# A change to a kernel

A Trainium2 kernel in raw Bass. Each change is traced through the code before it is run; then its result is given, and at the end why.

## The kernel

This version passes the check below. Parts that the changes do not touch are left out, as marked.

~~~python
import concourse.bass as bass
from concourse import mybir
from contextlib import ExitStack
INPUTS = ['x', 'src', 'dst', 'edge_attr_3', 'L0_gnn_W1', 'L0_gnn_b1', 'L0_gnn_W2',
          'L0_mix_Wq', 'L0_mix_Wk', 'L0_mix_Wv', 'L0_mix_Wo', 'L0_mix_bo', 'L0_mix_ln1_g', 'L0_mix_ln1_b',
          'L0_mix_W1', 'L0_mix_b1', 'L0_mix_W2', 'L0_mix_b2', 'L0_mix_ln2_g', 'L0_mix_ln2_b',
          'L0_ffn_gate_w', 'L0_ffn_gate_b', 'L0_ffn_w1', 'L0_ffn_b1', 'L0_ffn_w2', 'L0_ffn_b2',
          'L0_ffn_gamma', 'L0_ffn_beta']
def build(nc, x, src, dst, edge_attr, gnn_W1, gnn_b1, gnn_W2,
          Wq, Wk, Wv, Wo, bo, ln1_g, ln1_b, W1, b1, W2, b2, ln2_g, ln2_b,
          gate_w, gate_b, ew1, eb1, ew2, eb2, gamma, beta, out):
    f32, f32r, bf16, i32 = mybir.dt.float32, mybir.dt.float32r, mybir.dt.bfloat16, mybir.dt.int32
    ALU, ACT, AX = mybir.AluOpType, mybir.ActivationFunctionType, mybir.AxisListType
    ds = bass.ds
    N, D = x.shape
    T = 125
    NT = N // T
    GT = 5
    NG = NT // GT
    KD = D // 128
    L = Wq.shape[0]
    H, DH = 8, D // 8
    FF = W1.shape[2]
    NF = FF // 128
    SCALE = DH ** -0.25
# ... lines 26 to 29 left out
    ET = 125
    ST = 4
    SE = ST * ET
    NS = E // SE
    EP = 100
    EC = NS // EP
    NPAIR = NS + NT - 1
# ... lines 37 to 42 left out
    NE, F = ew1.shape[0], ew1.shape[2]
    NFE = F // 128
    SL = 128
    SPLIT = ((0, 112), (112, T))
    MT = (2 * N + NE * (SL - 1)) // SL
# ... lines 48 to 52 left out
    attr_d = dram("attr_d", (NPAIR, ST * 9, ET), bf16)
    brow_d = dram("brow_d", (L, 3, D), bf16)
    erow_d = dram("erow_d", (NE, 3, D), bf16)
    zn_d = dram("zn_d", (N, D), f32)
    nT_d = dram("nT_d", (NG, 128, KD * (GT * T + 1)), f32)
    y_d = [dram(f"y{i}_d", (N + SL, D), f32) for i in range(2)]
    with ExitStack() as ctx:
        def sb(name, shape, dt=f32):
            return ctx.enter_context(nc.sbuf_tensor(name, shape, dt))
# ... lines 62 to 66 left out
        def sem(name):
            return ctx.enter_context(nc.semaphore(name))
        X = sb("X", [T, NT * D])
        agg = sb("agg", [T, NT * D])
        ident = sb("ident", [128, 128])
        identb = sb("identb", [128, 128], bf16)
        ones = sb("ones", [128, 128])
        onesb = sb("onesb", [128, 128], bf16)
# ... lines 75 to 92 stand in the diff
        TTW = GT * T + 1
        TT = sb("TT", [128, KD, TTW])
        TTQ = sb("TTQ", [128, KD, TTW])
        TTQ_flat = TTQ[:, :, :].rearrange("p k n -> p (k n)")
        xT_all = TTQ_flat[:, 0:2 * KD * 128].rearrange("p (i k n) -> p i k n", i=2, n=128)
        QT = sb("QT", [128, KD, GT * T])
# ... lines 99 to 105 stand in the diff
        std5 = sb("std5", [T, GT])
        mvA = sb("mvA", [T, NT, 2])
        stdA = sb("stdA", [T, NT])
        rstd_t = sb("rstd_t", [T, NT])
        shift_t = sb("shift_t", [T, NT])
        st5b = sb("st5b", [T, GT, 6])
        mv5b = sb("mv5b", [T, GT, 2])
# ... lines 113 to 119 stand in the diff
        pm = sb("pm", [128, KD])
        nb = sb("nb", [128, 2, KD])
        cdiff = sb("cdiff", [128, 2, KD])
        corr = sb("corr", [128, 2, 2, KD])
        rk = sb("rk", [128, KD])
# ... lines 125 to 131 stand in the diff
        inv_row = over("inv_row", [T, 2, NT, SL], bf16)
        G = sb("G", [ET, PG * ST, D])
        z = sb("z", [ET, 2, 2 * D])
        zr = sb("zr", [ET, PG, 2, 2 * D], f32r)
        router = over("router", [T, NT * NE * 4 + NE + 2 * GT * NE], f32)
        zl = sb("zl", [ET, 2, 2 * D], f32r)
        onehot = sb("onehot", [ET, PG, ST, T], f32r)
        aT = sb("aT", [128, PG, ET], bf16)
# ... lines 140 to 145 left out
        tile_i = sb("tile_i", [PQ, EC], i32)
# ... lines 147 to 150 left out
        rounds_i = sb("rounds_i", [1, 1], i32)
# ... lines 152 to 155 left out
        SC = hid[:, :, :].rearrange("p f n -> p (f n)")
        dst_tiles = eT[0:EP, :, :].rearrange("p k n -> p (k n)")[:, 0:EC * SE].bitcast(i32)
# ... lines 158 to 197 left out
        gam_s = sb("gam_s", [128, D])
# ... lines 199 to 203 left out
        at_i, row_i = (sb(n, [T, 2 * NT], i32) for n in ("at_i", "row_i"))
        at_b, row_b = (sb(n, [T, 2 * NT], bf16) for n in ("at_b", "row_b"))
        slot_t = sb("slot_t", [SL, MT])
        slot_tok = sb("slot_tok", [SL, MT], i32)
        slot_row = sb("slot_row", [SL, MT], i32)
        slot_w = sb("slot_w", [SL, MT])
# ... lines 210 to 218 left out
        w1t = sb("w1t", [T, NT])
        w2t = sb("w2t", [T, NT])
        e21 = sb("e21", [T, NT])
        NTE, GTE = NT * NE, GT * NE
        sel12 = router[:, 0:2 * NTE]
        mask, counted = router[:, 2 * NTE:3 * NTE], router[:, 3 * NTE:4 * NTE + NE]
# ... lines 225 to 231 stand in the diff
        te = sb("te", [T, NE])
        ce = sb("ce", [T, NE])
        ste = sb("ste", [T, NE])
        onee = sb("onee", [T, NT])
        ejf = sb("ejf", [1, MT])
        ej_row = sb("ej_row", [1, MT], i32)
        ej_hits, ej_sum, ej_col = sb("ej_hits", [XB, NE]), sb("ej_sum", [XB, 1]), sb("ej_col", [XB, 1], i32)
        te_i, te_s = (sb(n, [T, NE], i32) for n in ("te_i", "te_s"))
# ... lines 240 to 253 stand in the diff
        W2_rows = rows_of(W2_s[:, :, :].rearrange("p f d -> p (f d)"))
        XN_B = (es, W2_rows, es, W2_rows, es)
        X_B = (V_rows, W1_rows, qe, G[:, 0:GT, :], hn)
        YB = ((es, qe), (hn, G[:, 0:GT, :]), (V_rows, W1_rows),
              (rows_of(SC), W2_rows), (rows_of(SC, GT * D), rows_of(SC, 2 * GT * D)))
        chosen = agg[:, 0:NT * MT].bitcast(bf16).rearrange("p (k t m) -> p k t m", k=2, m=MT)
        weighed = agg[:, NT * MT:4 * NT * MT].bitcast(bf16).rearrange("p (k t j m) -> p k t j m", k=2, t=NT, m=MT)
        browf, browr = (M_s[0:L + NE, i, :] for i in range(2))
        PROW = (es, qe)
        x_in = [sem(f"x_in{i}") for i in range(NG)]
        gw_in, par_in, dst_in, br_in, late_in = sem("gw_in"), sem("par_in"), sem("dst_in"), sem("br_in"), sem("late_in")
        consts, cdep, wparts_done, ws_done, wT_T, wT_cp = (sem(n) for n in ("consts", "cdep", "wparts_done", "ws_done", "wT_T", "wT_cp"))
        brp_done, brow_out, brow_z = sem("brp_done"), sem("brow_out"), sem("brow_z")
        bo_in, bo_scaled = sem("bo_in"), sem("bo_scaled")
        pid_done, r_mask = sem("pid_done"), sem("r_mask")
        pstat, paggr, p_mv, pstd, prstd = (sem(n) for n in ("pstat", "paggr", "p_mv", "pstd", "prstd"))
        w4_in = sem("w4_in")
        p_out = [sem(f"p_out{i}") for i in range(2)]
        xn_out, zn_out = sem("xn_out"), sem("zn_out")
        zmade = sem("zmade")
        base_step, bc_ready = sem("base_step"), sem("bc_ready")
        t_step, t_idx, rows_in, t_cast, t_T, t_cp, a_split, rounds_done = (sem(n) for n in (
            "t_step", "t_idx", "rows_in", "t_cast", "t_T", "t_cp", "a_split", "rounds_done"))
        a_out = [sem(f"a_out{i}") for i in range(AB)]
        st_ready, e_done, z_done, r_done, lo_done, oh_done, s_done, acc_done = (sem(n) for n in (
            "st_ready", "e_done", "z_done", "r_done", "lo_done", "oh_done", "s_done", "acc_done"))
        g_in = [sem(f"g_in{i}") for i in range(PG * ST)]
        at_in = [sem(f"at_in{i}") for i in range(PG)]
        settle_pool, settle_pe = (sem(f"settle_{n}") for n in ("pool", "pe"))
        ring_full, ring_act, row_full, row_dve = (sem(n) for n in ("ring_full", "ring_act", "row_full", "row_dve"))
        hn_done = sem("hn_done")
        wA_in, wQ_in, wF_in = sem("wA_in"), sem("wQ_in"), sem("wF_in")
        a_stat, a_aggr, a_mv, a_std, a_rstd = (sem(n) for n in ("a_stat", "a_aggr", "a_mv", "a_std", "a_rstd"))
        a_shift = sem("a_shift")
        b_stat, b_aggr, b_std, b_rstd = (sem(n) for n in ("b_stat", "b_aggr", "b_std", "b_rstd"))
        l_init, k_max, nb_done, cd_done, corr_done = (sem(n) for n in (
            "l_init", "k_max", "nb_done", "cd_done", "corr_done"))
        cn_done, rk_done, key_summed = sem("cn_done"), sem("rk_done"), sem("key_summed")
        nT_out, nT_in = [sem(f"nT_out{i}") for i in range(2)], sem("nT_in")
        q_max, q_exp, q_sum, q_rec, q_norm = (sem(n) for n in ("q_max", "q_exp", "q_sum", "q_rec", "q_norm"))
        edges_done, x_added, zn_made = sem("edges_done"), sem("x_added"), sem("zn_made")
        c_ss, c_nrm, c_rn, c_y, c_stat, c_aggr, c_std, c_rstd = (sem(n) for n in (
            "c_ss", "c_nrm", "c_rn", "c_y", "c_stat", "c_aggr", "c_std", "c_rstd"))
        r_step, r_e21, r_exp, r_rank, r_pos, r_split, r_half = (sem(n) for n in (
# ... lines 298 to 308 stand in the diff
        TT_PIECES = (slice(0, PAD), slice(PAD + 1, TTW))
        def tile(buf, t, n=1):
            return buf[:, ds(t * D, n * D)]
        LNU = 2 * KD
        RP = ((0, 2), (2, 3), (3, 5))
        NRP = len(RP)
# ... lines 315 to 323 left out
        RING_C, ROW_C = RING_A + L * RING_L, ROW_A + L * ROW_L
        RING_E, ROW_E = RING_C + 3 * NRP * NG, ROW_C + (NRP + 1) * NG
        ring_x = [RING_C + 2 * NRP * g + NRP * max(g - 2, 0) for g in range(NG)]
        ring_agg = [u + NRP for u in ring_x]
        ring_z = [ring_agg[g + 2] + NRP if g + 2 < NG else RING_E - NRP * (NG - g) for g in range(NG)]
# ... lines 329 to 391 left out
        def dve_low(ge, s):
            for k in range(2):
                nc.vector.wait_ge(r_done, ge * 2 + (k + 1))
                nc.vector.scalar_tensor_tensor(zl[:, k, :], z[:, k, :], 0.0, zr[:, s, k, :].bitcast(f32), ALU.max, ALU.subtract).then_inc(lo_done, 1)
        def dve_acc(ge, reg):
# ... lines 397 to 399 left out
            nc.vector.tensor_tensor(part, sum_bank[0:T, 0:D], part, ALU.add).then_inc(acc_done, 1)
# ... lines 401 to 407 left out
        def dve_edges(e, ge, group, s, first=False, last=False):
# ... lines 409 to 412 left out
            for k in range(2):
# ... lines 414 to 416 left out
                nc.vector.tensor_tensor(z[:, k, :], edge_bank[k][0:ET, :],
                                        G[:, ST * s + 2 * k:ST * s + 2 * k + 2, :].rearrange("p j d -> p (j d)"),
                                        ALU.add).then_inc(z_done, 1)
# ... lines 420 to 424 left out
        def pool_edges(r):
            def group(e, ge, s):
                nc.gpsimd.tensor_copy(stage[s][:, :], src_T[:, ds(e * (PG * ST), PG * ST)]).then_inc(st_ready, 1)
# ... lines 428 to 430 left out
                for j in range(PG * ST):
# ... lines 432 to 435 left out
                    nc.gpsimd.indirect_dma_start(G[:, j, :], None, P_d[:, :],
                                                 bass.IndirectOffsetOnAxis(ap=stage[s][:, j:j + 1], axis=0)).then_inc(g_in[j], 16)
# ... lines 438 to 440 left out
        def sp_attr(ge, e, s, first=False):
            if not first:
                nc.sync.wait_ge(e_done, ge * 2 - 2)
            nc.sync.dma_start(aT[0:3 * ST * 9, s, :], attr_d[ds(e, 1)].to_broadcast([3, ST * 9, ET])).then_inc(at_in[s], 16)
        def dve_tables_a(r):
# ... lines 446 to 450 left out
            if not isinstance(r, int):
                nc.vector.tensor_scalar(pid[:, :], pid[:, :], float(NPAIR), None, ALU.add).then_inc(pid_done, 1)
                nc.vector.wait_ge(pid_done, r)
            for c in range(EC):
                step(nc.vector.tensor_scalar(junk, cum[:, :], pid[:, c:c + 1], None, ALU.is_le, ALU.add, accum_out=tile_f[:, c:c + 1]))
                step(nc.vector.scalar_tensor_tensor(junk, cum[:, :], pid[:, c:c + 1], dg[:, :], ALU.is_le, ALU.mult,
                                                    accum_out=gsum[:, c:c + 1]))
# ... lines 458 to 461 left out
            nc.vector.tensor_tensor(spread_b, ident[0:PQ, 0:PQ].unsqueeze(1).to_broadcast([PQ, EC, PQ]),
                                    blkc[:, :].unsqueeze(2).to_broadcast([PQ, EC, PQ]), ALU.mult).then_inc(t_cast, 1)
        def dve_tables_b(r):
            nc.vector.wait_ge(rows_in, r * (3 * EC * 16) + 3 * EC * 16)
            nc.vector.tensor_copy(src_rows, src_rows.bitcast(i32)).then_inc(t_cast, 1)
            nc.vector.tensor_tensor(dst_rows.rearrange("p (c e) -> p c e", e=SE),
                                    dst_rows.bitcast(i32).rearrange("p (c e) -> p c e", e=SE),
                                    blk125[:, :].unsqueeze(2).to_broadcast([PQ, EC, SE]), ALU.subtract).then_inc(t_cast, 1)
# ... lines 470 to 543 left out
        def _(sp):
# ... lines 545 to 559 left out
            def load(dst_ap, src_ap, s):
                sp.dma_start(dst_ap, src_ap).then_inc(s, 16)
# ... lines 562 to 597 left out
            sp.dma_start(bo8[:, :], bo.rearrange("l d -> (l d)").unsqueeze(0).to_broadcast([128, L * D])).then_inc(bo_in, 16)
# ... lines 599 to 606 left out
            sp.wait_ge(zmade, 2)
# ... lines 608 to 612 left out
            sp.dma_start(erow_d, bparts[L:L + NE, :, :]).then_inc(eb_out, 16)
            sp.wait_ge(brow_out, 16)
            sp.wait_ge(brow_z, 1)
            for l in range(L):
                sp.dma_start(brow[0:3, l * D:(l + 1) * D], brow_d[l]).then_inc(brow_out, 16)
            sp.dma_start(gw_s[:, :, :], gate_w.rearrange("(k p) e -> p k e", p=128)).then_inc(late_in, 16)
            sp.dma_start(gb_s[:, :], gate_b.unsqueeze(0).to_broadcast([T, NE])).then_inc(late_in, 16)
            sp.dma_start(gam_s[:, :], gamma.unsqueeze(0).to_broadcast([128, D])).then_inc(late_in, 16)
# ... lines 621 to 634 left out
            def load_rows(to, rows, g, done):
                for a, b in SPLIT:
                    sp.dma_start(to[a:b, :, :], rows[g * GT * T:(g + 1) * GT * T, :].rearrange("(t p) d -> p t d", p=T)[a:b]).then_inc(done, 16)
            def load_normalised_T(g):
                sp.dma_start(TTQ_flat, nT_d[g]).then_inc(nT_in, 16)
            for l in range(L):
# ... lines 641 to 643 left out
                for g in range(NG):
# ... lines 645 to 650 left out
                    if g == NG - 2:
                        sp.wait_ge(ring_full, ring_k(l, g) + 4)
# ... lines 653 to 683 left out
            sp.wait_ge(ring_full, ring_p(L - 1, NG - 1) + 2 * NF)
            load_rows(X_B[1], x, 1, x_in[1])
            sp.wait_ge(row_full, ROW_C)
            load_rows(XN_B[1], xn_d, 1, rows_back[1])
            more_rounds(sp, rounds, sp_tables, lambda r: attr_group(r * NEG, 0), lambda e, ge: attr_group(ge, e),
                        lambda r: attr_group(r * NEG + (NEG - 1), NEG - 1))
            load_rows(X_B[2], x, 2, x_in[2])
            load_rows(X_B[4], x, 4, x_in[4])
            sp.wait_ge(ring_full, ring_x[0] + NRP)
            load_rows(XN_B[2], xn_d, 2, rows_back[2])
            sp.wait_ge(edges_done, 1)
            load_rows(X_B[3], x, 3, x_in[3])
            for i in range(2):
                sp.dma_start(y_d[i][N:N + SL, :], gam_s[:, :]).then_inc(y_out, 16)
            sp.wait_ge(ring_full, ring_x[1] + NRP)
            load_rows(XN_B[3], xn_d, 3, rows_back[3])
            sp.wait_ge(ring_full, ring_x[2] + NRP)
            load_rows(XN_B[4], xn_d, 4, rows_back[4])
            def keep_rows(g):
                sp.wait_ge(zn_made, g * GT + GT)
                for a, b in SPLIT:
                    sp.dma_start(zn_d[g * GT * T:(g + 1) * GT * T, :].rearrange("(t p) d -> p t d", p=T)[a:b],
                                 agg[a:b, g * GT * D:(g + 1) * GT * D].rearrange("p (t d) -> p t d", d=D)).then_inc(zn_out, 16)
                for a, b in SPLIT:
                    sp.dma_start(y_d[0][g * GT * T:(g + 1) * GT * T, :].rearrange("(t p) d -> p t d", p=T)[a:b],
                                 agg[a:b, g * GT * D:(g + 1) * GT * D].rearrange("p (t d) -> p t d", d=D)).then_inc(y_out, 16)
            for g in range(NG):
                keep_rows(g)
            def expert_tile(m, s, first=False):
# ... lines 713 to 736 stand in the diff
                    for a, b in SPLIT:
                        sp.dma_start(out[(g * GT + j) * T + a:(g * GT + j) * T + b, :], YB[g][0][a:b, j, :]).then_inc(out_done, 16)
            sp.wait_ge(out_done, NT * 32)
        @block.gpsimd
        def _(pool):
            for t, v in ((ident, 0.0), (identb, 0.0), (headmask, 1.0), (tri, 1.0)):
# ... lines 743 to 745 left out
            pool.memset(epsc[:, :], EPS).then_inc(consts, 1)
# ... lines 747 to 768 left out
            pool.iota(thr2[:, :], [[NPAIR, ROUNDS]], base=0, channel_multiplier=0, allow_small_or_imprecise_dtypes=True).then_inc(consts, 1)
            pool.iota(jt[:, :], [[1, MT]], base=0, channel_multiplier=0, allow_small_or_imprecise_dtypes=True).then_inc(consts, 1)
            pool.iota(pid[:, :], [[PQ, EC]], base=0, channel_multiplier=1, allow_small_or_imprecise_dtypes=True).then_inc(consts, 1)
            pool.memset(brow[:, :], 0.0).then_inc(brow_z, 1)
            pool.memset(aT[:, :, :], 1.0).then_inc(zmade, 1)
            pool.memset(agg[:, :], 0.0).then_inc(consts, 1)
            pool.memset(zeros[:, :], 0.0).then_inc(zmade, 1)
# ... lines 776 to 779 left out
            for q in range(4):
                for j in range(3):
                    for h in range(KD):
# ... lines 783 to 785 left out
                        pool.tensor_copy(WS[:, h, q, 3 * ST * 9 + j:3 * ST * 9 + j + 1], wparts[:, j, h, EA:EA + 1]).then_inc(ws_done, 1)
# ... lines 787 to 791 left out
            def gathers(e):
                for j in range(PG * ST):
                    if j % 2 == 0:
                        pool.wait_ge(z_done, e * (2 * PG) + j // 2 + 1)
                    at = e * PG * ST + j
                    pool.indirect_dma_start(G[:, j, :], None, P_d[:, :],
                                            bass.IndirectOffsetOnAxis(ap=src_T[:, at:at + 1], axis=0)).then_inc(g_in[j], 16)
            rounds = round_count(pool)
            for e in range(NEG):
                gathers(e)
                if e == 0:
                    pool.wait_ge(bo_in, 16)
                    pool.tensor_scalar(bo8[:, :], bo8[:, :], 1.0 / H, None, ALU.mult).then_inc(bo_scaled, 1)
# ... lines 805 to 807 left out
                pool_attr(r)
                pool.wait_ge(t_cp, pool.snap(r * 5 + 5))
                pool.sem_inc(settle_pool, 1)
            more_rounds(pool, rounds, pool_tables, pool_edges, None, lambda r: None)
            for g in range(NG):
                part = tile(X, g * GT, GT).rearrange("p (j d) -> p j d", d=D)
# ... lines 814 to 839 stand in the diff
                add_rows(m)
        @block.scalar
        def _(act):
            act.sem_inc(ring_act, 1)
            def std(to, var, s):
                act.activation(to, var, ACT.Sqrt, bias=epsc[0:T, :]).then_inc(s, 1)
            def features(u, loc, gain, shift, to=TT):
                for pc, (a, b) in enumerate(PC):
                    for k in range(KD):
                        i = KD * pc + k
                        act.wait_ge(ring_full, u + i + 1)
                        act.activation(to[:, k, TT_PIECES[pc]], RING[(loc + i) % 3][:, 0:(b - a) * T], ACT.Identity,
                                       bias=shift(k), scale=gain(k)).then_inc(ring_act, 1)
            def copy_tile(u, loc, to, w, parts=128):
                act.wait_ge(ring_full, u + 1)
                act.activation(to, RING[loc % 3][0:parts, 0:256].rearrange("p (k n) -> p k n", k=KD)[:, :, 0:w], ACT.Copy).then_inc(ring_act, 1)
            act.wait_ge(consts, 20)
            def input_std(g):
                act.wait_ge(p_mv, g + 1)
                std(stdA[:, g * GT:(g + 1) * GT], mvA[:, g * GT:(g + 1) * GT, 1], pstd)
            def deviations(a, b, kept):
                act.wait_ge(a_mv, kept)
                std(stdA[:, a * GT:b * GT], mvA[:, a * GT:b * GT, 1], a_std)
# ... lines 863 to 876 left out
            act.activation(W1T[:, :, :].rearrange("p k d -> p (k d)"), bank[6][:, :], ACT.Copy).then_inc(wT_cp, 1)
            for i in range(2):
                act.wait_ge(wT_T, 2 + i)
                act.activation(W2T[:, 2 * i:2 * i + 2, :].rearrange("p k d -> p (k d)"), bank[7 if i == 0 else 5][:, :], ACT.Copy).then_inc(wT_cp, 1)
            for g in range(NG):
                for i, (a, b) in enumerate(RP):
                    u = NRP * g + i
                    act.wait_ge(ring_full, u + 1)
# ... lines 885 to 894 left out
            act.activation(Wst[:, :], bank[3][:, :].bitcast(bf16), ACT.Copy).then_inc(wT_cp, 1)
            act_tables(0)
            with nc.allow_non_contiguous_dma(reason="short vectors to columns"):
                act.dma_start(b1_all[:, :].rearrange("p (h j) -> p h j", j=2), eb1.rearrange("e (h p j) -> p (e h) j", p=128, j=2)).then_inc(b1_in, 16)
# ... lines 899 to 908 left out
            for l in range(L):
# ... lines 910 to 912 left out
                def first_rows(g, js):
                    for j in js:
                        n = g * GT + j
                        act.activation(NORM[g % 2][:, j, :], tile(X, n), ACT.Identity, bias=shift_t[:, n:n + 1],
                                       scale=rstd_t[:, n:n + 1]).then_inc(hn_done, 1)
                def q_softmax(g):
                    act.wait_ge(row_dve, row_q(l, g) + NRP + 1)
                    act.activation(qe[:, :, :], qe[:, :, :], ACT.Exp, scale=SCALE).then_inc(q_exp, 1)
# ... lines 921 to 923 left out
                def queries_T(g):
                    u = ring_qT(l, g)
                    for i, (a, b) in enumerate(RP):
                        act.wait_ge(ring_full, u + i + 1)
                        act.activation(QT[:, :, a * T:b * T], RING[(u + i - RING_A) % 3][:, 0:KD * (b - a) * T].rearrange("p (k n) -> p k n", k=KD),
                                       ACT.Copy).then_inc(ring_act, 1)
                for g in range(NG):
                    u0, q0 = ring_k(l, g), l * (2 * NG) + g * 2
                    for pc, (a, b) in enumerate(PC):
                        act.wait_ge(cd_done, q0 + pc + 1)
                        act.activation(corr[:, g % 2, pc, :], cdiff[:, pc, :], ACT.Exp).then_inc(corr_done, 1)
                        for h in range(KD):
                            act.activation(eT[:, h, a * T:b * T], RING[(u0 + 2 * pc + h - RING_A) % 3][:, 0:(b - a) * T], ACT.Exp,
                                           bias=nb[:, pc, h:h + 1], scale=SCALE,
                                           accum_out=piece_sum[:, g % 2, pc, h:h + 1]).then_inc(ring_act, 1)
# ... lines 939 to 954 left out
                    for i, (a, b) in enumerate(RP):
                        u = ring_k(l, g + 1) - NRP + i
                        act.wait_ge(ring_full, u + 1)
# ... lines 958 to 964 left out
                act.wait_ge(ring_full, uM + 1)
                for k in range(KD):
                    ins = act.activation(ctxF[:, k, :], RING[(uM - RING_A) % 3][:, k * D:k * D + D], ACT.Identity,
                                         bias=ln_col(l, 1, k), scale=ln_col(l, 0, k))
# ... lines 969 to 978 left out
                for g in range(NG):
                    u0, e0 = ring_p(l, g), step_p(l, g)
                    for f in range(NF):
                        for pc, (a, b) in enumerate(PC):
                            u = u0 + 2 * f + pc
                            act.wait_ge(ring_full, u + 1)
                            act.activation(hid[:, f, a * T:b * T], RING[(u - RING_A) % 3][:, 0:(b - a) * T], ACT.Gelu,
                                           bias=b1_s[:, l * NF + f:l * NF + f + 1]).then_inc(ring_act, 1)
# ... lines 987 to 1005 left out
            def pairs_T(u, to):
                for i, (a, b) in enumerate(RP):
                    act.wait_ge(ring_full, u + i + 1)
# ... lines 1009 to 1012 left out
            def lengths(g):
                for i, (a, b) in enumerate(RP):
                    act.wait_ge(row_dve, row_out[g] + i + 2)
                    for j in range(a, b):
                        act.activation(sqj[:, j, :], HLB[g % 2][:, j, :], ACT.Square, accum_out=ss[:, j:j + 1]).then_inc(c_ss, 1)
                act.wait_ge(c_ss, g * GT + GT)
                act.activation(nrm[:, :], ss[:, :], ACT.Sqrt).then_inc(c_nrm, 1)
            pairs_T(ring_agg[0], TT)
            for g in range(NG):
# ... lines 1022 to 1028 left out
                act.wait_ge(c_aggr, g * GT + GT)
                std(std5[:, :], mv5[:, :, 1], c_std)
# ... lines 1031 to 1034 left out
            act.activation(inv_tile[:, :, :, 0:MT].rearrange("p k t m -> p (k t) m"), chosen[:, :, :, :].rearrange("p k t m -> p (k t) m"),
                           ACT.Copy, scale=tok_p[:, :]).then_inc(r_half, 1)
            def slots_T(u, s):
                act.wait_ge(ring_full, u + 1)
                act.activation(xT[s][:, :, :], RING[0][:, 0:KD * SL].rearrange("p (k n) -> p k n", k=KD), ACT.Copy).then_inc(ring_act, 1)
            def hidden(u, s):
                act.wait_ge(ring_full, u + 1)
                for c in range(NFE):
                    ins = act.activation(hT[s % 2][:, c, :], RING[1 + s % 2][:, c * SL:(c + 1) * SL], ACT.Relu, bias=b1e[s][:, c:c + 1])
                ins.then_inc(ring_act, 1)
            def expert_tile(m, s, last=False):
                u = m * 2 + (RING_E + 1)
                if not last:
                    slots_T(u, (s + 1) % 2)
                hidden(u + (0 if last else 1), s)
            slots_T(RING_E, 0)
            hidden(RING_E + 1, 0)
            slots_T(RING_E + 2, 1)
            for i in range(MT // XB - 1):
                for t in range(XB):
# ... lines 1055 to 1063 stand in the diff
            pe.sem_inc(cn_done, 1)
            pe.wait_ge(consts, 20)
            pe.wait_ge(gw_in, 32)
            for k in range(KD):
                for h in range(KD):
                    ins = pe.transpose(bank[6][:, 256 * k + 128 * h:256 * k + 128 * h + 128], gW1[:, h, 128 * k:128 * k + 128], ident[:, :])
            ins.then_inc(wT_T, 1)
# ... lines 1071 to 1104 left out
            def normalised_T(n, u, rows):
                for pc, (a, b) in enumerate(PC):
                    for k in range(KD):
# ... lines 1108 to 1112 left out
                        ins.then_inc(ring_full, 1)
            SETS = 2 * NG
            pe.wait_ge(wT_cp, 3)
            for g in range(NG):
                for i, (a, b) in enumerate(RP):
# ... lines 1118 to 1123 left out
                    ins.then_inc(ring_full, 1)
# ... lines 1125 to 1137 left out
            for l in range(L):
# ... lines 1139 to 1142 left out
                def queries_T(g):
                    pe.wait_ge(q_norm, l * NG + g + 1)
                    for i, (a, b) in enumerate(RP):
# ... lines 1146 to 1150 left out
                        ins.then_inc(ring_full, 1)
# ... lines 1152 to 1169 left out
                for g in range(NG):
                    u0, uT = ring_k(l, g), ring_k(l, g + 1) - NRP
                    pe.wait_ge(ring_act, u0 + 1)
                    for pc, (a, b) in enumerate(PC):
                        for h in range(KD):
# ... lines 1175 to 1182 left out
                            ins.then_inc(ring_full, 1)
# ... lines 1184 to 1191 left out
                    for i, (a, b) in enumerate(RP):
# ... lines 1193 to 1198 left out
                        ins.then_inc(ring_full, 1)
# ... lines 1200 to 1208 left out
                ins.then_inc(ring_full, 1)
# ... lines 1210 to 1218 left out
                for h in range(KD):
                    pe.matmul(row_of(rM + NRP + 1 + h)[:, 0:D], ctxT[:, h, :], Wo_s[:, h, :], start=True, stop=True).then_inc(row_full, 1)
# ... lines 1221 to 1232 left out
                for g in range(NG):
# ... lines 1234 to 1236 left out
                    for f in range(NF):
                        part = slice(128 * f, 128 * f + 128)
                        for pc, (a, b) in enumerate(PC):
# ... lines 1240 to 1245 left out
                            ins.then_inc(ring_full, 1)
# ... lines 1247 to 1267 left out
            def pairs_T(u, rows):
                for i, (a, b) in enumerate(RP):
# ... lines 1270 to 1274 left out
                    ins.then_inc(ring_full, 1)
            def graph_T(g):
                pe.wait_ge(rows_back[g], 32)
# ... lines 1278 to 1290 left out
            pe.wait_ge(acc_done, pe.snap(rounds * NPAIR + 1))
# ... lines 1292 to 1327 left out
            for n, (k, a, b) in enumerate(INV_PARTS):
                pe.wait_ge(inv_cp, 2 + n + 1)
                for t in range(a, b):
                    ins = pe.matmul(RING[2][:, 0:2 * MT], inv_row[:, k, t, :], inv_tile[:, k, t, :], start=k == 0 and t == 0,
                                    stop=k == 1 and t == NT - 1)
                if b == NT:
                    ins.then_inc(inv_done, 1)
            def slots_T(mi, s):
                pe.wait_ge(xs_in[s], mi * 16 + 16)
                for k in range(KD):
# ... lines 1338 to 1351 stand in the diff
                pe.matmul(ROW[s % 2][:, 0:D], onesb[:, :], b2e[s], start=False, stop=True).then_inc(row_full, 1)
            def expert_tile(m, mi, s, first=False, last=False):
# ... lines 1354 to 1360 stand in the diff
                if not first:
                    pe.wait_ge(ring_act, u + 1)
                    down(m - 1, mi - (s == 0), (s - 1) % XB)
            pe.wait_ge(ring_act, RING_E + 1)
            slots_T(0, 0)
            expert_tile(0, 0, 0, first=True)
            def slot_weights(k):
                pe.wait_ge(w_made, 3 * k + 3)
                for t in range(NT):
                    ins = pe.matmul(bank[1][:, 0:3 * MT], inv_row[:, k, t, :], weighed[:, k, t, :, :].rearrange("p j m -> p (j m)"),
# ... lines 1371 to 1373 left out
            pe.wait_ge(ring_act, RING_E + 4)
            expert_tile(1, 0, 1)
            slot_weights(1)
            for m in range(2, XB + 1):
                expert_tile(m, m // XB, m % XB)
            with pe.Fori(1, MT // XB - 1) as i:
                for t in range(XB):
                    s = (1 + t) % XB
                    expert_tile(i * XB + (1 + t), i + (1 + t) // XB, s)
            for m in range(MT - XB + 1, MT):
                expert_tile(m, m // XB, m % XB, last=m == MT - 1)
            pe.wait_ge(ring_act, 2 * MT + RING_E + 1)
            down(MT - 1, (MT - 1) // XB, (MT - 1) % XB)
        @block.vector
        def _(dve):
# ... lines 1389 to 1398 left out
            def aggregate(s_stat, s_aggr, n, st, mv):
                for j in range(GT):
                    dve.wait_ge(s_stat, n + j + 1)
                    dve.bn_aggr(mv[:, j, :], st[:, j, :]).then_inc(s_aggr, 1)
            def stats(rows, s_stat, s_aggr, n, st, mv):
                for j in range(GT):
                    dve.bn_stats(st[:, j, :], rows(j)).then_inc(s_stat, 1)
                aggregate(s_stat, s_aggr, n, st, mv)
            def keep_stats(g, n, s_aggr, s_mv):
                dve.wait_ge(s_aggr, n + GT)
                dve.tensor_copy(mvA[:, ds(g * GT, GT), :], mv5[:, :, :]).then_inc(s_mv, 1)
# ... lines 1410 to 1413 left out
            def input_rows(g):
# ... lines 1415 to 1417 left out
                for n in range(g * GT, (g + 1) * GT):
                    dve.tensor_scalar(tile(X, n), tile(X, n), mvA[:, n:n + 1, 0], rstd_t[:, n:n + 1], ALU.subtract, ALU.mult).then_inc(hn_done, 1)
# ... lines 1420 to 1423 left out
            def edge_tiles():
# ... lines 1425 to 1432 left out
                dve.tensor_tensor(spread, ident[0:EP, 0:EP].unsqueeze(1).to_broadcast([EP, 2 * EC, EP]),
                                  hlb[:, :].unsqueeze(2).to_broadcast([EP, 2 * EC, EP]), ALU.mult).then_inc(bc_ready, 1)
            def attr_weights():
# ... lines 1436 to 1441 left out
                dve.tensor_tensor(w4r[:, :, :], w4[:, :, :], wparts[:, 0, :, :], ALU.subtract).then_inc(wparts_done, 1)
# ... lines 1443 to 1445 left out
                dve.tensor_tensor(wparts[:, 2, :, :], w4r[:, :, :], wparts[:, 1, :, :], ALU.subtract).then_inc(wparts_done, 1)
            def bias_rows():
# ... lines 1448 to 1450 left out
                dve.tensor_tensor(browr[:, :], browf[:, :], bparts[:, 0, :], ALU.subtract).then_inc(brp_done, 1)
# ... lines 1452 to 1454 left out
                dve.tensor_tensor(bparts[:, 2, :], browr[:, :], bparts[:, 1, :], ALU.subtract).then_inc(brp_done, 1)
# ... lines 1456 to 1469 left out
            def normalised(g, rows=hn, js=range(GT)):
                for j in js:
                    dve.tensor_scalar(rows[:, j, :], tile(X, g * GT + j), mvA[:, ds(g * GT + j, 1), 0], rstd_t[:, ds(g * GT + j, 1)],
                                      ALU.subtract, ALU.mult).then_inc(hn_done, 1)
            def inverse_std(a, b, n):
# ... lines 1475 to 1477 left out
                dve.scalar_tensor_tensor(shift_t[:, a * GT:b * GT], mvA[:, a * GT:b * GT, 0], -1.0, rstd_t[:, a * GT:b * GT],
                                         ALU.mult, ALU.mult).then_inc(a_shift, 1)
# ... lines 1480 to 1696 left out
            def rows_sum(g):
# ... lines 1698 to 1704 left out
                for j in range(GT):
                    part = tile(X, g * GT + j)
                    dve.scalar_tensor_tensor(part, rows[:, j, :], rn[:, j:j + 1], part, ALU.mult, ALU.add).then_inc(c_y, 1)
                dve.wait_ge(c_y, g * GT + GT)
                stats(lambda j: tile(X, g * GT + j), c_stat, c_aggr, g * GT, st5, mv5)
            def experts_input(g):
                dve.wait_ge(c_std, g + 1)
                dve.reciprocal(rs5b[:, :], std5[:, :]).then_inc(c_rstd, 1)
                dve.wait_ge(c_rstd, g + 1)
                for j in range(GT):
                    dve.tensor_scalar(tile(agg, g * GT + j), tile(X, g * GT + j), mv5[:, j, 0:1], rs5b[:, j:j + 1],
                                      ALU.subtract, ALU.mult).then_inc(zn_made, 1)
            def logits(g):
                r = row_gate[g]
                dve.wait_ge(row_full, r + 1)
                dve.tensor_tensor(LG[:, g * GTE:(g + 1) * GTE].rearrange("p (t e) -> p t e", e=NE),
                                  ROW[(r - ROW_A) % 2][0:T, 0:GTE].rearrange("p (t e) -> p t e", e=NE),
                                  gb_s[:, :].unsqueeze(1).to_broadcast([T, GT, NE]), ALU.add).then_inc(row_dve, 1)
            def top_two(g):
# ... lines 1724 to 1739 left out
                for t in range(g * GT, (g + 1) * GT):
                    add = dve.tensor_tensor(counted[:, (t + 1) * NE:(t + 2) * NE], counted[:, t * NE:(t + 1) * NE],
# ... lines 1742 to 1744 left out
                add.then_inc(r_mask, 1)
# ... lines 1746 to 1757 left out
            dve.tensor_tensor(e21[:, :], m2[:, :], m1[:, :], ALU.subtract).then_inc(r_e21, 1)
# ... lines 1759 to 1781 left out
            dve.tensor_tensor(chosen[:, :, :, :].rearrange("p k t m -> p (k t) m"), iota_s[:, 0:MT].unsqueeze(1).to_broadcast([T, 2 * NT, MT]),
                              at_b[:, :].unsqueeze(2).to_broadcast([T, 2 * NT, MT]), ALU.is_equal).then_inc(r_split, 1)
            dve.wait_ge(r_split, 3)
            for k in range(2):
                dve.tensor_tensor(inv_tile[:, k, :, MT:2 * MT], chosen[:, k, :, :], tok_t[:, :].unsqueeze(2).to_broadcast([T, NT, MT]),
                                  ALU.mult).then_inc(inv_cp, 1)
# ... lines 1788 to 1792 left out
            dve.scalar_tensor_tensor(slot_tok[:, :], slot_t[:, :], float(T), RING[2][:, 0:MT], ALU.mult, ALU.add).then_inc(inv_done, 1)
            dve.tensor_scalar(slot_t[:, :], slot_t[:, :], 0.0, spare_row[:, :], ALU.is_equal, ALU.mult).then_inc(row_made, 1)
# ... lines 1795 to 1797 left out
            then(dve.tensor_tensor(w2t[:, :], w1t[:, :], e21[:, :], ALU.mult))
            for k, w in enumerate((w1t, w2t)):
                then(dve.tensor_copy(wpart[:, k, 0, :], w[:, :]))
                then(dve.tensor_tensor(wrest[:, k, :], w[:, :], wpart[:, k, 0, :], ALU.subtract))
                then(dve.tensor_copy(wpart[:, k, 1, :], wrest[:, k, :]))
                then(dve.tensor_tensor(wpart[:, k, 2, :], wrest[:, k, :], wpart[:, k, 1, :], ALU.subtract))
                for j in range(3):
                    dve.tensor_tensor(weighed[:, k, :, j, :], chosen[:, k, :, :],
                                      wpart[:, k, j, :].unsqueeze(2).to_broadcast([T, NT, MT]), ALU.mult).then_inc(w_made, 1)
            dve.wait_ge(row_made, 1)
            dve.wait_ge(inv_done, 3)
            dve.tensor_tensor(slot_row[:, :], slot_tok[:, :], slot_t[:, :], ALU.add).then_inc(row_made, 1)
            then(dve.tensor_tensor(ejc, ce[0:1, :].unsqueeze(1).to_broadcast([1, MT, NE]),
                                   jt[0:1, :].unsqueeze(2).to_broadcast([1, MT, NE]), ALU.is_le))
            then(dve.tensor_reduce(ejf[:, :], ejc, AX.X, ALU.add))
            dve.tensor_scalar(ej_row[:, :], ejf[:, :], float(NE - 1), None, ALU.min).then_inc(ej_done, 1)
            dve.wait_ge(w_slots, 2)
            then(dve.tensor_copy(slot_w[:, :], bank[1][:, 0:MT]))
            for j in (1, 2):
                then(dve.tensor_tensor(slot_w[:, :], bank[1][:, j * MT:(j + 1) * MT], slot_w[:, :], ALU.add))
            for m in range(MT):
                dve.wait_ge(row_full, m + (ROW_E + 1))
                if m >= 2:
                    dve.wait_ge(sum_out[m % 2], m // 2 * 16)
                dve.tensor_scalar(yo[m % 2][:, :], ROW[m % 2][:, 0:D], slot_w[:, m:m + 1], None, ALU.mult).then_inc(row_dve, 1)
# ... lines 1823 to 1841 stand in the diff
            measure(0)
            for g in range(NG):
                if g + 1 < NG:
                    measure(g + 1)
                finish(g)
def kernel(**inputs):
# ... lines 1848 to 1860 left out
~~~

## The check

Each version is built for the chip and then run in the instruction-level simulator with its race detector on. The run must end, and the outputs must be finite and agree with the reference within bounds. A version can fail by a data race, a semaphore race, a deadlock, NaN or inf, wrong values, a read of memory that it has not written, or a refusal by the build. The simulator fills memory that was never written with NaN and refuses most reads of bytes that still belong to an earlier tile.

## Change 1, to the kernel above

~~~diff
--- before.py
+++ after.py
@@ -75,18 +75,23 @@
         iota_n = sb("iota_n", [128, T])
         headmask = sb("headmask", [128, 128])
         epsc = sb("epsc", [128, 1])
-        Wq_s, Wk_s, Wv_s, Wo_s = (sb(f"W{n}_s", [128, KD, D]) for n in "qkvo")
+        W_att = sb("W_att", [128, 4 * KD * D])
+        Wq_s, Wk_s, Wv_s, Wo_s = (W_att[:, i * KD * D:(i + 1) * KD * D].rearrange("p (k d) -> p k d", d=D) for i in range(4))
         W1_s = sb("W1_s", [128, KD, FF])
         W2_s = sb("W2_s", [128, NF, D])
         lnp = sb("lnp", [128, L * 8])
         b1_s = sb("b1_s", [128, L * NF])
+        XB, XS = 8, 4
         brow = sb("brow", [128, L * D], bf16)
-        bo8 = sb("bo8", [128, L * D])
-        W1T = sb("W1T", [128, KD, D])
-        W2T = sb("W2T", [128, 2 * KD, D])
-        Wst = sb("Wst", [128, 4 * D], bf16)
-        hn = sb("hn", [T, GT, D])
-        es = sb("es", [T, GT, D])
+        W_out = sb("W_out", [128, (L + 2 * KD) * D])
+        bo8 = W_out[:, 0:L * D]
+        M_s, ctxS = (W_out[:, (L + i * KD) * D:(L + (i + 1) * KD) * D].rearrange("p (k d) -> p k d", d=D) for i in range(2))
+        W_gnn = sb("W_gnn", [128, (3 * KD + 2) * D])
+        W1T = W_gnn[:, 0:KD * D].rearrange("p (k d) -> p k d", d=D)
+        W2T = W_gnn[:, KD * D:3 * KD * D].rearrange("p (k d) -> p k d", d=D)
+        Wst = W_gnn[:, 3 * KD * D:(3 * KD + 2) * D].bitcast(bf16)
+        hn_es = sb("hn_es", [128, 2 * GT * D])
+        hn, es = (hn_es[0:T, i * GT * D:(i + 1) * GT * D].rearrange("p (j d) -> p j d", d=D) for i in range(2))
         qe = sb("qe", [T, GT, D])
         inv_tile = over("inv_tile", [T, 2, NT, 2 * MT], bf16)
         PAD = PC[0][1] * T
@@ -99,7 +104,6 @@
         hn2 = sb("hn2", [T, GT, D])
         eT = sb("eT", [128, KD, GT * T])
         hid = sb("hid", [128, NF, GT * T])
-        M_s = sb("M_s", [128, KD, D])
         b1_all = sb("b1_all", [128, NE * NFE])
         st5 = sb("st5", [T, GT, 6])
         mv5 = sb("mv5", [T, GT, 2])
@@ -113,7 +117,6 @@
         std5b = sb("std5b", [T, GT])
         rs5b = sb("rs5b", [T, GT])
         rs5 = sb("rs5", [T, GT])
-        ctxS = sb("ctxS", [128, KD, D])
         key_sum = sb("key_sum", [128, KD])
         piece_sum = sb("piece_sum", [128, 2, 2, KD])
         ctxT = sb("ctxT", [128, KD, 128])
@@ -125,7 +128,8 @@
         qm = sb("qm", [T, GT, H])
         qs = sb("qs", [T, GT, H])
         qr = sb("qr", [T, GT, H])
-        src_T = sb("src_T", [ET, NPAIR * ST], i32)
+        src_TB = sb("src_TB", [128, NPAIR * ST], i32)
+        src_T, b2x = src_TB[0:ET, :], src_TB[:, 0:(XB - L) * D // 2].bitcast(bf16)
         dst_T = sb("dst_T", [ET, NPAIR * ST])
         blk_row = sb("blk_row", [1, NPAIR], i32)
         stage = [sb(f"stage{i}", [ET, PG * ST], i32) for i in range(2)]
@@ -225,7 +229,6 @@
         lg2, rtmp = (router[:, 4 * NTE + NE + GTE * i:4 * NTE + NE + GTE * (i + 1)] for i in range(2))
         eT_flat = eT[:, :, :].rearrange("p k n -> p (k n)")
         chosen_at, slotp = eT_flat[0:T, 0:2 * NTE], eT_flat[0:T, 2 * NTE:3 * NTE]
-        XB = 4
         INV_PARTS = ((0, 0, NT), (1, 0, 15), (1, 15, NT))
         jt = sb("jt", [T, MT])
         ejc = eT_flat[0:1, 0:MT * NE].rearrange("p (m e) -> p m e", e=NE)
@@ -240,14 +243,17 @@
         posf = sb("posf", [T, 2 * NT])
         pos = sb("pos", [T, 2 * NT], i32)
         W1e = [W1_s[:, :, F * i:F * i + F] for i in range(2)] + [
-            SC[:, KD * F * i:KD * F * (i + 1)].rearrange("p (k f) -> p k f", f=F) for i in range(2)]
+            SC[:, KD * F * i:KD * F * (i + 1)].rearrange("p (k f) -> p k f", f=F) for i in range(2)] + [
+            buf[:, 0:KD * F].rearrange("p (k f) -> p k f", f=F) for buf in (hn_es, W_att, W_out, W_gnn)]
         W2e = [W2_s[:, NFE * i:NFE * i + NFE, :] for i in range(2)] + [
-            SC[:, 2 * KD * F + NFE * D * i:2 * KD * F + NFE * D * (i + 1)].rearrange("p (c d) -> p c d", d=D) for i in range(2)]
+            SC[:, 2 * KD * F + NFE * D * i:2 * KD * F + NFE * D * (i + 1)].rearrange("p (c d) -> p c d", d=D) for i in range(2)] + [
+            buf[:, KD * F:KD * F + NFE * D].rearrange("p (c d) -> p c d", d=D) for buf in (hn_es, W_att, W_out, W_gnn)]
         b1e = [sb(f"b1e{i}", [128, NFE]) for i in range(XB)]
-        b2e = [brow[:, D * i:D * i + D] for i in range(XB)]
+        b2e = [brow[:, D * i:D * i + D] for i in range(L)] + [b2x[:, D * i:D * i + D] for i in range(XB - L)]
         xs = [TTQ_flat[:, (KD + i) * D:(KD + i) * D + D] for i in range(2)] + [TT[:, i, 0:D] for i in range(2)]
         xT = [xT_all[:, i, :, :] for i in range(2)]
         hT = [QT[:, i, 0:NFE * SL].rearrange("p (c n) -> p c n", n=SL) for i in range(2)]
+        tot, neg, sqs = (sb(n, [T, 2, GT]) for n in ("tot", "neg", "sqs"))
         yo = [sb("yo0", [128, D])[:, :], eT[:, 1, D:2 * D]]
         rows_of = lambda flat, at=0: flat[0:T, at:at + GT * D].rearrange("p (j d) -> p j d", d=D)
         W1_rows = rows_of(W1_s[:, :, :].rearrange("p k f -> p (k f)"))
@@ -298,11 +304,13 @@
             "r_step", "r_e21", "r_exp", "r_rank", "r_pos", "r_split", "r_half"))
         xb_done, ej_done, inv_done, inv_cp = sem("xb_done"), sem("ej_done"), sem("inv_done"), sem("inv_cp")
         b1_in, eb_out = sem("b1_in"), sem("eb_out")
-        xs_in, w1_in, w2_in = ([sem(f"{n}_in{i}") for i in range(XB)] for n in ("xs", "w1", "w2"))
+        xs_in = [sem(f"xs_in{i}") for i in range(XS)]
+        w_in = [sem(f"w_in{i}") for i in range(XB)]
         y_out, row_made, w_made, w_slots, y_sum = (sem(n) for n in ("y_out", "row_made", "w_made", "w_slots", "y_sum"))
         sum_out = [sem(f"sum_out{i}") for i in range(2)]
         rows_back = [sem(f"rows_back{g}") for g in range(NG)]
         f_n, out_done = sem("f_n"), sem("out_done")
+        y_mean = sem("y_mean")
         def tt_cols(j):
             at = j * T + (j >= PC[0][1])
             return slice(at, at + T)
@@ -713,24 +721,31 @@
                 ex = sp.value_load(ej_col[m:m + 1, 0:1] if first else ej_row[0:1, ds(m, 1)], min_val=0, max_val=NE - 1)
                 if not first:
                     sp.wait_ge(row_dve, m + (ROW_E + 2 - XB))
-                load(W1e[s], ew1[ds(ex, 1)].rearrange("o (k p) f -> p (o k) f", p=128), w1_in[s])
-                load(b1e[s][:, :], b1_all[:, ds(ex * NFE, NFE)], w1_in[s])
-                load(W2e[s].rearrange("p (h j) d -> p h (j d)", j=2), ew2[ds(ex, 1)].rearrange("o (h p j) d -> p (o h) (j d)", p=128, j=2), w2_in[s])
-                load(b2e[s][0:3, :], erow_d[ds(ex, 1)].rearrange("o r d -> (o r) d"), w2_in[s])
+                load(W1e[s], ew1[ds(ex, 1)].rearrange("o (k p) f -> p (o k) f", p=128), w_in[s])
+                load(b1e[s][:, :], b1_all[:, ds(ex * NFE, NFE)], w_in[s])
+                load(W2e[s].rearrange("p (h j) d -> p h (j d)", j=2), ew2[ds(ex, 1)].rearrange("o (h p j) d -> p (o h) (j d)", p=128, j=2), w_in[s])
+                load(b2e[s][0:3, :], erow_d[ds(ex, 1)].rearrange("o r d -> (o r) d"), w_in[s])
             sp.wait_ge(b1_in, 16)
             sp.wait_ge(eb_out, 16)
             sp.wait_ge(ej_done, 1)
             for s in range(XB):
+                if s == L:
+                    sp.wait_ge(zmade, 3)
+                if s == 6:
+                    sp.wait_ge(xs_in[0], 16)
                 expert_tile(s, s, first=True)
             sp.wait_ge(ej_done, 2)
             with sp.Fori(1, MT // XB) as i:
                 for s in range(XB):
                     expert_tile(i * XB + s, s)
+            def load_sum(g, i):
+                load_rows(YB[g][i], y_d[i], g, rows_back[g])
             for i in range(2):
                 sp.wait_ge(sum_out[i], MT // 2 * 16)
-            for g in range(NG):
+                load_sum(0, i)
+            for g in range(1, NG):
                 for i in range(2):
-                    load_rows(YB[g][i], y_d[i], g, rows_back[g])
+                    load_sum(g, i)
             for g in range(NG):
                 for j in range(GT):
                     sp.wait_ge(f_n, g * (2 * GT) + GT + j + 1)
@@ -814,26 +829,27 @@
                 pool.wait_ge(x_in[g], 64)
                 pool.wait_ge(row_dve, row_f2(L - 1, g) + NRP + 1)
                 pool.tensor_tensor(part, part, X_B[g][:, :, :], ALU.add).then_inc(x_added, 1)
+            pool.memset(b2x, 0.0).then_inc(zmade, 1)
             pool.wait_ge(inv_done, 3)
             pool.wait_ge(late_in, 64)
             def slot_rows(m):
-                if m >= XB:
-                    pool.wait_ge(ring_full, RING_E + 1 + max(2 * (m - XB) - (m > XB + 1), 0))
-                pool.indirect_dma_start(xs[m % XB], None, zn_d[:, :],
-                                        bass.IndirectOffsetOnAxis(ap=slot_tok[:, m:m + 1], axis=0)).then_inc(xs_in[m % XB], 16)
+                if m >= XS:
+                    pool.wait_ge(ring_full, RING_E + 1 + max(2 * (m - XS) - (m > XS + 1), 0))
+                pool.indirect_dma_start(xs[m % XS], None, zn_d[:, :],
+                                        bass.IndirectOffsetOnAxis(ap=slot_tok[:, m:m + 1], axis=0)).then_inc(xs_in[m % XS], 16)
             def add_rows(m):
                 pool.wait_ge(row_dve, m + (ROW_E + 2))
                 if m >= 2:
                     pool.wait_ge(sum_out[m % 2], m // 2 * 16)
                 pool.indirect_dma_start(y_d[m % 2][:, :], bass.IndirectOffsetOnAxis(ap=slot_row[:, m:m + 1], axis=0), yo[m % 2][:, :], None,
                                         compute_op=ALU.add).then_inc(sum_out[m % 2], 16)
-            for m in range(XB):
+            for m in range(XS):
                 slot_rows(m)
             pool.wait_ge(row_made, 2)
             pool.wait_ge(y_out, 2 * NG * 32 + 32)
             for m in range(MT):
-                if m + XB < MT:
-                    slot_rows(m + XB)
+                if m + XS < MT:
+                    slot_rows(m + XS)
                 if m % 8 == 4 and m // 8 < NG:
                     part = tile(X, m // 8 * GT, GT).rearrange("p (t d) -> p t d", d=D)
                     pool.tensor_tensor(part, part, bet_s[0:T, :].unsqueeze(1).to_broadcast([T, GT, D]), ALU.add).then_inc(xb_done, 1)
@@ -1055,9 +1071,15 @@
                     expert_tile(i * XB + (1 + t), (1 + t) % XB)
             for m in range(MT - XB + 1, MT):
                 expert_tile(m, m % XB, last=m == MT - 1)
+            def squares(g):
+                act.wait_ge(y_mean, g + 1)
+                for j in range(GT):
+                    act.activation(YB[g][1][:, j, :], YB[g][0][:, j, :], ACT.Square, bias=neg[:, g % 2, j:j + 1],
+                                   accum_out=sqs[:, g % 2, j:j + 1]).then_inc(c_ss, 1)
+                act.wait_ge(c_ss, NT + (g + 1) * GT)
+                act.activation((std5b if g % 2 else std5)[:, :], sqs[:, g % 2, :], ACT.Sqrt, bias=epsc[0:T, :], scale=1.0 / D).then_inc(c_std, 1)
             for g in range(NG):
-                act.wait_ge(c_aggr, g * GT + (NT + GT))
-                std(*((std5b[:, :], mv5b[:, :, 1]) if g % 2 else (std5[:, :], mv5[:, :, 1])), c_std)
+                squares(g)
         @block.tensor
         def _(pe):
             pe.sem_inc(s_done, 2)
@@ -1338,14 +1360,13 @@
                     ins = pe.transpose(RING[0][:, SL * k:SL * (k + 1)], xs[s][:, 128 * k:128 * k + 128], ident[:, :])
                 ins.then_inc(ring_full, 1)
             def up(mi, s):
-                pe.wait_ge(w1_in[s], mi * 32 + 32)
+                pe.wait_ge(w_in[s], mi * 64 + 64)
                 for c in range(NFE):
                     for k in range(KD):
                         ins = pe.matmul(RING[1 + s % 2][:, c * SL:(c + 1) * SL], W1e[s][:, k, c // 2 * 256 + c % 2:c // 2 * 256 + 256:2], xT[s % 2][:, k, :],
                                         start=k == 0, stop=k == KD - 1)
                 ins.then_inc(ring_full, 1)
             def down(m, mi, s):
-                pe.wait_ge(w2_in[s], mi * 32 + 32)
                 pe.wait_ge(row_dve, m + ROW_E)
                 for c in range(NFE):
                     pe.matmul(ROW[s % 2][:, 0:D], hT[s % 2][:, c, :], W2e[s][:, c, :], start=c == 0, stop=False)
@@ -1354,7 +1375,7 @@
                 u = m * 2 + (RING_E + 1)
                 pe.wait_ge(ring_act, u + 1 if first else u)
                 if not last and not first:
-                    slots_T(mi + (s + 1) // XB, (s + 1) % XB)
+                    slots_T(mi * (XB // XS) + (s + 1) // XS, (s + 1) % XS)
                 up(mi, s)
                 if first:
                     slots_T(0, 1)
@@ -1823,19 +1844,19 @@
             dve.wait_ge(xb_done, NG)
             def measure(g):
                 dve.wait_ge(rows_back[g], 96)
-                st, mv = (st5b, mv5b) if g % 2 else (st5, mv5)
                 for j in range(GT):
-                    dve.tensor_tensor(YB[g][0][:, j, :], YB[g][0][:, j, :], YB[g][1][:, j, :], ALU.add).then_inc(y_sum, 1)
+                    dve.scalar_tensor_tensor(YB[g][0][:, j, :], YB[g][0][:, j, :], 1.0, YB[g][1][:, j, :], ALU.mult, ALU.add,
+                                             accum_out=tot[:, g % 2, j:j + 1]).then_inc(y_sum, 1)
                 dve.wait_ge(y_sum, g * GT + GT)
-                stats(lambda j: YB[g][0][:, j, :], c_stat, c_aggr, g * GT + NT, st, mv)
+                dve.tensor_scalar(neg[:, g % 2, :], tot[:, g % 2, :], -1.0 / D, None, ALU.mult).then_inc(y_mean, 1)
+                dve.wait_ge(y_mean, g + 1)
             def finish(g):
-                y, mv, dev, rs = YB[g][0], *((mv5b, std5b, rs5b) if g % 2 else (mv5, std5, rs5))
+                y, dev, rs = YB[g][0], *((std5b, rs5b) if g % 2 else (std5, rs5))
                 dve.wait_ge(c_std, g + (NG + 1))
                 dve.reciprocal(rs[:, :], dev[:, :]).then_inc(c_rstd, 1)
-                dve.wait_ge(c_aggr, g * GT + (NT + GT))
                 for j in range(GT):
-                    dve.scalar_tensor_tensor(y[:, j, :], y[:, j, :], mv[:, j, 0:1], gam_s[0:T, :], ALU.subtract, ALU.mult).then_inc(f_n, 1)
-                dve.wait_ge(c_rstd, g + (NG + 1))
+                    dve.scalar_tensor_tensor(y[:, j, :], y[:, j, :], neg[:, g % 2, j:j + 1], gam_s[0:T, :], ALU.add, ALU.mult).then_inc(f_n, 1)
+                dve.wait_ge(c_rstd, NG + g + 1)
                 for j in range(GT):
                     dve.wait_ge(f_n, g * (2 * GT) + j + 1)
                     dve.scalar_tensor_tensor(y[:, j, :], y[:, j, :], rs[:, j:j + 1], tile(X, g * GT + j), ALU.mult, ALU.add).then_inc(f_n, 1)
~~~

### Trace

1. Diff, in order.
   - Wq_s to Wo_s become views of `W_att`. bo8, M_s and ctxS become views of `W_out`. W1T, W2T and Wst become views of `W_gnn`. hn and es become views of `hn_es`. XB goes from 4 to 8 and XS=4 is new.
   - src_T and b2x are views of `src_TB`.
   - W1e, W2e, b1e and b2e have eight slots; tot, neg and sqs are new.
   - w1_in and w2_in merge into w_in[8]; xs_in[4] stays; y_mean is new.
   - SP gets new waits (zmade 3, xs_in[0] 16), and group 0's first load is hoisted between the sum_out waits.
   - Pool zeroes b2x and uses XS for the row slots.
   - ACT replaces std by `squares`. PE has new counts. DVE `measure`/`finish` take the mean from accum_out.

2. Slot sizes. KD*128=D and the 256-wide copies give D=256, KD=2. YB has five entries, so NG=5, NT=25, N=3125. The old brow held four D-wide slots, so L≥4. W1e and W2e divide W1_s and W2_s in two, and hT must fit 625 columns; F=512, NFE=4 fits. A slot is then KD*F + NFE*D = 1024+1024 = 2048 words. W_att is 4·2·256=2048, W_out at L=4 is (4+4)·256=2048, W_gnn is (6+2)·256=2048 and hn_es is 2560. All hold one slot, three of them exactly, on all 128 partitions.

3. Does b2x fit in src_TB? It needs (8-4)·256/2 = 512 int32 columns. src_TB has NPAIR*4 columns, NPAIR=NS+24. NS=EC·100; EC=2 gives 224 pairs and 896 columns, while EC=1 gives 496. E is not printed. The code handles EC as a real dimension (`spread_b` with EC blocks, pid iota `[[PQ, EC]]`), and 2·500 columns fit eT's 1250. The printed lines lean to EC=2, leaving a small open risk.

4. Does MT divide by 8? MT=(6250+127·NE)//128; NE=8 gives 7266//128=56=7·8. NE is not printed. At NE=8 SP covers 0..7 then 8..55. PE covers 0, 1, 2..8, then i=1..5 with m=8i+1..8i+8 (9..48), then 49..55. ACT covers 1..48, then 49..55. These agree.

5. xs counts. Tile m=8mi+s transposes m+1: index 2mi+(s+1)//4, slot (s+1)%4. m=7: count 2, slot 0, wait 48; tile 8 is the third gather into slot 0, 48. m=11 (mi=1, s=3): count 3, slot 0, wait 64, tile 12 the fourth. m=54 (mi=6, s=6): 12+1=13, slot 3; 55//4=13. Pool's ring_full thresholds keep distance four. These close.

6. w_in. Four loads of 16 give 64 per use, and `pe.wait_ge(w_in[s], mi * 64 + 64)` in up is the full count. Does down lose its order? down(m-1) follows up(m-1) on PE, which already waited for all four loads. ACT's b1e read follows up's ring_full. Reload of tile 8 waits for row_dve ROW_E+2, tile 0's evacuation, after its down. Tile 55 waits ROW_E+49, tile 47's. Increments of the next use come only after PE passed the previous wait, so a partial count cannot mix uses.

7. b2x content. onesb contracts 128 partitions while the load fills only rows 0:3, so the rest must be zero. `pool.memset(b2x, 0.0).then_inc(zmade, 1)` is the third zmade increment, and SP waits for 3 before slot 4. aT and zeros give the earlier two. Can memset hit live src_T? Pool's g=3 addition waits x_in[3] at 64, whose load SP issues only after edges_done 1; DVE consumed the gathers by then. The offsets are no longer read. Closed.

8. Old contents of the aliased slots. M_s, ctxS and W_att serve the prelude and attention; W1T serves the prelude, and W2T the graph rows that routing needs. Wst and the edge work end by edges_done. X_B[4]=hn is read by Pool before x_added, and XN_B[4]=es by PE in graph_T(4); both feed the rows that routing needs. SP's slot loads follow ej_done 1, which DVE gives in the routing stage. The exact line is left out, but slots 0 to 3 overwrote W1_s, W2_s and hid behind the same wait. hn and es within one tensor are disjoint columns.

9. Deadlock by SP's new waits? Slot 6 waits for the first gather. Pool reaches it after memset, inv_done 3 and late_in 64; inv_done comes from PE and DVE work placed before any expert weight is needed, and late_in was issued by SP earlier. No cycle. Later increments of xs_in[0] need PE to have passed 16, so the wait is single-valued. SP's zmade 3 comes before Pool's inv_done wait.

10. Hoisted load_sum(0,0) writes es after sum_out[0]=MT/2·16, all even tiles. es overlaps columns 1280 to 2047 of slot 4. Tiles using it have m%8==4, last 52 at NE=8, an even one, so its matmuls precede sum_out[0].

11. Tail. DVE adds into YB[g][0] with accum_out in tot, waits y_sum, writes neg=-tot/D, and waits y_mean. ACT waits y_mean g+1, then overwrites YB[g][1], whose DVE readers finished at y_sum. c_ss: lengths gave NT=25; g=0 waits 30, g=4 waits 50. Sqrt(sqs/D+eps) is the deviation. c_std waits 6..10 match five earlier increments. finish overwrites y only after c_std, so ACT's reads are over, and adds neg, which equals subtracting the mean.

12. Parity reuse: does measure(2) overwrite neg, tot or sqs of g=0 while in use? DVE runs measure(0), measure(1), finish(0), measure(2). finish(0) waited c_std 6, covering ACT's reads of neg and sqs, and waited f_n and c_rstd. ACT's squares(2) needs y_mean 3, after these. Holds for std5 as well.

13. Legality and space. Operands are SBUF fp32 from partition 0; accum_out on scalar_tensor_tensor is already used for gsum. ej_col has eight partitions since XB is defined earlier. Growth is small: four b1e of 16 B, three statistics of 40 B, padding; semaphores grow by one.

14. Forecast: counts and lifetimes close on the printed lines. The riskiest access is the slot 4 load and b2x over hn_es and src_T, closed by ej_done, edges_done and zmade 3. Residual risk lies in E, NE and omitted readers. The version is expected to pass.

Verdict before the run: it passes the check (chance of passing: 80 in 100).

### Result

The version passed the check. It also gave the right result on a Trainium2 chip.

## Why change 1 passed

A near version failed with a data race:

~~~text
RaceCondition: Single-core race (core 0)
WRITE(hn_es) without proper synchronization with prior op READ(hn_es) which is PE instruction #6886, but this WRITE is only synchronized with PE instructions through #6884. The current op is SDMA packets on HWDGE queue of SP (qSPDynamicHW) engines 0,1,2,3,4,5,6,7,8,9,10,11,12,13,14,15 (#691 on engine 0).
Prior Instruction I-19267 :  PE Matmult out=[dt.float32@bank0_set:[[512, 128], [1, 256]]] in=[dt.float32@hn_es_set+1280:[[2560, 128], [1, 256]], dt.float32@QT_set+753:[[1250, 128], [1, 128]]] start_tensor_calc=False stop_tensor_calc=False tile_size=(128, 128) tile_position=(0, 0) 
[cut]
~~~

From that version to this one:

~~~diff
--- before.py
+++ after.py
@@ -245,8 +245,8 @@
         W1e = [W1_s[:, :, F * i:F * i + F] for i in range(2)] + [
             SC[:, KD * F * i:KD * F * (i + 1)].rearrange("p (k f) -> p k f", f=F) for i in range(2)] + [
-            buf[:, 0:KD * F].rearrange("p (k f) -> p k f", f=F) for buf in (W_att, W_out, W_gnn, hn_es)]
+            buf[:, 0:KD * F].rearrange("p (k f) -> p k f", f=F) for buf in (hn_es, W_att, W_out, W_gnn)]
         W2e = [W2_s[:, NFE * i:NFE * i + NFE, :] for i in range(2)] + [
             SC[:, 2 * KD * F + NFE * D * i:2 * KD * F + NFE * D * (i + 1)].rearrange("p (c d) -> p c d", d=D) for i in range(2)] + [
-            buf[:, KD * F:KD * F + NFE * D].rearrange("p (c d) -> p c d", d=D) for buf in (W_att, W_out, W_gnn, hn_es)]
+            buf[:, KD * F:KD * F + NFE * D].rearrange("p (c d) -> p c d", d=D) for buf in (hn_es, W_att, W_out, W_gnn)]
         b1e = [sb(f"b1e{i}", [128, NFE]) for i in range(XB)]
         b2e = [brow[:, D * i:D * i + D] for i in range(L)] + [b2x[:, D * i:D * i + D] for i in range(XB - L)]
~~~

The place easiest to break is the early read-back of group 0. SP waits only for `sum_out[0]` to reach `MT // 2 * 16` and then runs `load_sum(0, 0)`. That load writes `YB[0][0]`, which is `es`, columns 1280 to 2559 of `hn_es`. `sum_out[0]` counts only the adds of even tiles, so at that moment the odd last tile, MT-1, may still be in PE.

Here `hn_es` is slot 4. Its last tile, MT-4, is even, so that tile's `down`, its evacuation and its add all precede the completed count. Slot 7, which tile MT-1 uses, lies in `W_gnn`.

The near version listed `(W_att, W_out, W_gnn, hn_es)`, making `hn_es` slot 7. The reported matmul reads `hn_es_set+1280`, which is 1024+256, W2e chunk c=1. It also reads `QT_set+753`, which is 625+128, `hT[1]` chunk 1 and so an odd slot. This is a `down` in slot 7, likely of the last tile. The WRITE is an SP-queue DMA, likely the `es` load.

The code decides the order, and the message confirms the unordered pair: the wait on `sum_out[0]` orders PE only through the `down` of the last even tile. Earlier odd tiles are covered by program order, and the last tile is not.

The trace in hindsight. The forecast was right. Step 10 decided it: it found that `es` overlaps columns 1280 to 2047 of slot 4 and that the last user is an even tile. Step 14 named the slot 4 load and `b2x` as riskiest, while the near run broke at the read-back of step 10. EC=2 and NE=8 in steps 3 and 4 were inferred from unprinted E and NE. The pass supports enough room in `src_TB` and an MT that the loops cover. Step 8 rested on left-out lines for the order of `ej_done` after the last readers of `hn` and `es`. The simulator pass settles that order for the check, and the chip result was right.

To carry over. When a rotating weight slot is laid over a buffer that a later load reuses, and that load waits on only one of two parity semaphores, find the slot's last tile and check that it is no later than the last tile which the awaited semaphore counts.
